# A change to a kernel

A Trainium2 kernel in Tile for eight cores. Each change is traced through the code before it is run; then its result is given, and at the end why.

## The inputs

From the reference program:

~~~python
kernel_name = 'mk_xattn_seq_d2_seqx_r2_5af85a'
~~~

The reference program's inputs, by name, type and shape, before any split over the cores:

~~~text
x: bfloat16 [16, 256, 512]
ctx_1024: bfloat16 [16, 256, 512]
L0_xattn_ln1_g: bfloat16 [512]
L0_xattn_ln1_b: bfloat16 [512]
L0_xattn_ln2_g: bfloat16 [512]
L0_xattn_ln2_b: bfloat16 [512]
L0_xattn_ln3_g: bfloat16 [512]
L0_xattn_ln3_b: bfloat16 [512]
L0_xattn_a1_wq: bfloat16 [512, 512]
L0_xattn_a1_wk: bfloat16 [512, 512]
L0_xattn_a1_wv: bfloat16 [512, 512]
L0_xattn_a1_wo: bfloat16 [512, 512]
L0_xattn_a1_bo: bfloat16 [512]
L0_xattn_a2_wq: bfloat16 [512, 512]
L0_xattn_a2_wk: bfloat16 [512, 512]
L0_xattn_a2_wv: bfloat16 [512, 512]
L0_xattn_a2_wo: bfloat16 [512, 512]
L0_xattn_a2_bo: bfloat16 [512]
L0_xattn_ff_w1: bfloat16 [512, 4096]
L0_xattn_ff_b1: bfloat16 [4096]
L0_xattn_ff_w2: bfloat16 [2048, 512]
L0_xattn_ff_b2: bfloat16 [512]
L0_xattn_d_q1: bfloat16 [1]
L0_xattn_d_k1: bfloat16 [1]
L0_xattn_d_v1: bfloat16 [1]
L0_xattn_d_w1: bfloat16 [1]
L0_xattn_d_q2: bfloat16 [1]
L0_xattn_d_k2: bfloat16 [1]
L0_xattn_d_v2: bfloat16 [1]
L0_xattn_d_w2: bfloat16 [1]
L1_xattn_ln1_w: bfloat16 [512]
L1_xattn_ln1_b: bfloat16 [512]
L1_xattn_ln2_w: bfloat16 [512]
L1_xattn_ln2_b: bfloat16 [512]
L1_xattn_Wq: bfloat16 [512, 512]
L1_xattn_bq: bfloat16 [512]
L1_xattn_Wk: bfloat16 [512, 512]
L1_xattn_bk: bfloat16 [512]
L1_xattn_Wv: bfloat16 [512, 512]
L1_xattn_bv: bfloat16 [512]
~~~

## The kernel

This version passes the check below.

~~~python
import concourse.tile as tile
from concourse import mybir
from concourse.masks import make_identity
from concourse.kernels.custom_comms.mesh import tile_mesh_allgather_device
F32 = mybir.dt.float32
BF = mybir.dt.bfloat16
F16 = mybir.dt.float16
I8 = mybir.dt.int8
A = mybir.AluOpType
AF = mybir.ActivationFunctionType
AX = mybir.AxisListType
D = 512
N = 256
NB = 2
SCALE0 = 32 ** -0.5
MAGIC = 1024.0
def input_shard_spec():
    s = ("core_a", "core_b", "hbm")
    return {"x": (s, None, None), "ctx_1024": (s, None, None)}
def kernel(tc, ins, outs):
    nc = tc.nc
    I = {k.replace("L0_xattn_", "a_").replace("L1_xattn_", "l_"): v for k, v in ins.items()}
    out = outs[0]
    with (
        tc.sbuf_pool(name="const", bufs=1) as cp,
        tc.sbuf_pool(name="work", bufs=2) as wp,
        tc.sbuf_pool(name="soft", bufs=3) as sp,
        tc.psum_pool(name="psS", bufs=2) as psS,
        tc.psum_pool(name="psM", bufs=2) as psM,
        tc.psum_pool(name="psA", bufs=1) as psA,
        tc.psum_pool(name="psT", bufs=1) as psT,
    ):
        def load_w(name, ncols=D, rows=D, tag=None):
            k = rows // 128
            t = cp.tile([128, k, ncols], BF, name=name, tag=tag or name)
            nc.sync.dma_start(out=t[:], in_=I[name][:, :].rearrange("(k p) n -> p k n", p=128))
            return t
        def load_T(ap, cols, name):
            t = cp.tile([128, D // 128, cols], BF, name=name)
            nc.sync.dma_start_transpose(t[:], ap)
            return t
        x0 = []
        for b in range(NB):
            t = cp.tile([128, 2, D], BF, name=f"x0_{b}")
            nc.sync.dma_start(out=t[:], in_=I["x"][b, :, :].rearrange("(t p) d -> p t d", p=128))
            x0.append(t)
        rows = ["a_ln1_g", "a_ln1_b", "a_ln2_g", "a_ln2_b", "a_ln3_g", "a_ln3_b",
                "l_ln1_w", "l_ln1_b", "l_ln2_w", "l_ln2_b", "l_bq", "l_bk"]
        prow = cp.tile([80, 128], BF, name="prow")
        for i, nme in enumerate(rows):
            nc.scalar.dma_start(out=prow[4 * i:4 * i + 4, :], in_=I[nme][:].rearrange("(c p) -> c p", p=128))
        nc.scalar.dma_start(out=prow[48:80, :], in_=I["a_ff_b1"][:].rearrange("(c p) -> c p", p=128))
        dn = ["a_d_q1", "a_d_k1", "a_d_v1", "a_d_w1", "a_d_q2", "a_d_k2", "a_d_v2", "a_d_w2"]
        drow = cp.tile([1, 8], BF, name="drow")
        for i, nme in enumerate(dn):
            nc.scalar.dma_start(out=drow[0:1, i:i + 1], in_=I[nme][None, :])
        wq1, wk1, wv1 = load_w("a_a1_wq"), load_w("a_a1_wk"), load_w("a_a1_wv")
        ctx0 = []
        for b in range(NB):
            t = cp.tile([128, 2, D], BF, name=f"ctx_{b}")
            nc.sync.dma_start(out=t[:], in_=I["ctx_1024"][b, :, :].rearrange("(t p) d -> p t d", p=128))
            ctx0.append(t)
        ctxT = load_T(I["ctx_1024"][:, :, :].rearrange("b n d -> (b n) d"), NB * N, "ctxT")
        wk2, wv2, wo1, wq2 = load_w("a_a2_wk"), load_w("a_a2_wv"), load_w("a_a1_wo"), load_w("a_a2_wq")
        wkL = load_T(I["l_Wk"][:, :], D, "wkL")
        wvL = load_T(I["l_Wv"][:, :], D, "wvL")
        wqL = load_T(I["l_Wq"][:, :], D, "wqL")
        wo2 = load_w("a_a2_wo")
        w1 = load_w("a_ff_w1", ncols=4096, tag="big")
        w2 = load_w("a_ff_w2", rows=2048)
        ident = cp.tile([128, 128], BF, name="ident")
        make_identity(nc, ident[:])
        ones1 = cp.tile([1, 128], BF, name="ones1")
        nc.vector.memset(ones1[:], 1.0)
        m1024 = cp.tile([128, 1], BF, name="m1024")
        nc.vector.memset(m1024[:], -MAGIC)
        mhalf = cp.tile([128, 2], F32, name="mhalf")
        nc.vector.memset(mhalf[:], -0.5)
        epsc = cp.tile([128, 2], F32, name="epsc")
        nc.vector.memset(epsc[:], 1e-5)
        pc_ps = psT.tile([128, 80], BF, name="tp")
        nc.tensor.transpose(pc_ps[:], prow[:], ident[0:80, 0:80])
        pc = cp.tile([128, 80], F32, name="pc")
        nc.vector.tensor_copy(pc[:], pc_ps[:])
        col = {nme: pc[:, 4 * i:4 * i + 4] for i, nme in enumerate(rows)}
        b1 = pc[:, 48:80]
        dps = psM.tile([128, 8], F32, name="mm")
        nc.tensor.matmul(dps[:], ones1[:], drow[:], start=True, stop=True)
        dd = cp.tile([128, 8], F32, name="dd")
        nc.vector.tensor_copy(dd[:], dps[:])
        dinv = cp.tile([128, 8], F32, name="dinv")
        nc.vector.reciprocal(dinv[:], dd[:])
        sc = cp.tile([128, 2], F32, name="sc")
        nsc = cp.tile([128, 2], F32, name="nsc")
        dwv = cp.tile([128, 2], F32, name="dwv")
        for i in range(2):
            o = 4 * i
            nc.vector.tensor_scalar(sc[:, i:i + 1], dd[:, o:o + 1], dd[:, o + 1:o + 2], SCALE0, A.mult, A.mult)
            nc.vector.tensor_scalar(nsc[:, i:i + 1], sc[:, i:i + 1], -1.0, None, A.mult)
            nc.vector.tensor_scalar(dwv[:, i:i + 1], dd[:, o + 2:o + 3], dd[:, o + 3:o + 4], None, A.mult)
        bc = {}
        for nme in ("a_a1_bo", "a_a2_bo", "a_ff_b2", "l_bv"):
            t = cp.tile([128, D], BF, name="bc_" + nme)
            nc.scalar.dma_start(out=t[:], in_=I[nme][None, :].to_broadcast([128, D]))
            bc[nme] = t
        def ln_T(xt, g, bb, name):
            st = wp.tile([128, 2, 6], F32, name="st")
            mv = wp.tile([128, 2, 2], F32, name="mv")
            rs = wp.tile([128, 2], F32, name="rs")
            for t in range(2):
                nc.vector.bn_stats(st[:, t, :], xt[:, t, :])
            for t in range(2):
                nc.vector.bn_aggr(mv[:, t, :], st[:, t, :])
            nc.gpsimd.tensor_tensor(rs[:], mv[:, :, 1], epsc[:], A.add)
            nc.gpsimd.tensor_tensor(rs[:], rs[:], mhalf[:], A.pow)
            hn = wp.tile([128, 2, D], BF, name="hn")
            for t in range(2):
                nc.vector.tensor_scalar(hn[:, t, :], xt[:, t, :], mv[:, t, 0:1], rs[:, t:t + 1], A.subtract, A.mult)
            ps = psT.tile([128, 4, N], BF, name="tp")
            hT = wp.tile([128, 4, N], BF, name=name, tag="hT", bufs=3)
            for c in range(4):
                for t in range(2):
                    nc.tensor.transpose(ps[:, c, t * 128:(t + 1) * 128], hn[:, t, c * 128:(c + 1) * 128], ident[:])
            for c in range(4):
                nc.vector.tensor_scalar(hT[:, c, :], ps[:, c, :], g[:, c:c + 1], bb[:, c:c + 1], A.mult, A.add)
            return hT
        def proj_T(hT, w, evac):
            for m2 in range(2):
                ps = psM.tile([128, 2, N], F32, name="mm")
                for mm in range(2):
                    m = 2 * m2 + mm
                    for k in range(4):
                        nc.tensor.matmul(ps[:, mm, :], w[:, k, m * 128:(m + 1) * 128], hT[:, k, :],
                                         start=(k == 0), stop=(k == 3))
                evac(m2, ps)
        def proj_N(hT, w, evac):
            for t in range(2):
                ps = psM.tile([128, D], F32, name="mm")
                for k in range(4):
                    nc.tensor.matmul(ps[:], hT[:, k, t * 128:(t + 1) * 128], w[:, k, :],
                                     start=(k == 0), stop=(k == 3))
                evac(t, ps)
        def quant_to(dst, dcol, eng):
            def f(i, ps):
                q8 = wp.tile([128, 512], I8, name="q8", bufs=4)
                src = ps[:] if len(ps.shape) == 2 else ps[:].rearrange("p a b -> p (a b)")
                if eng == "v":
                    nc.vector.tensor_scalar(q8[:], src, dinv[:, dcol:dcol + 1], None, A.mult)
                else:
                    nc.scalar.activation(q8[:], src, AF.Copy, scale=dinv[:, dcol:dcol + 1])
                nc.gpsimd.tensor_copy(dst(i), q8[:])
            return f
        def q_proj(hT, w, dcol, name, eng):
            qT = wp.tile([128, 4, N], BF, name=name, tag=name[0] + "T", bufs=3 if name[0] == "q" else 4)
            proj_T(hT, w, quant_to(lambda i: qT[:, 2 * i:2 * i + 2, :].rearrange("p a b -> p (a b)"), dcol, eng))
            return qT
        def v_proj(hT, w, dcol, name, eng):
            v = wp.tile([128, 2, D], BF, name=name, tag="v", bufs=4)
            proj_N(hT, w, quant_to(lambda i: v[:, i, :], dcol, eng))
            cps = psA.tile([128, 4], F32, name="ao")
            for g in range(4):
                for kt in range(2):
                    nc.tensor.matmul(cps[:, g:g + 1], v[:, kt, g * 128:(g + 1) * 128], m1024[:],
                                     start=(kt == 0), stop=(kt == 1))
            cb = wp.tile([128, 4], F32, name=name + "cb")
            nc.vector.tensor_copy(cb[:], cps[:])
            return v, cb
        def attn0(qT, kT, v, cb, li):
            aoT = wp.tile([128, 4, N], BF, name="aoT")
            for g in range(4):
                e = sp.tile([128, 2, 4, N], F16, name="e", bufs=2)
                sums = sp.tile([128, 2, 4], F32, name="sums")
                r = sp.tile([128, 2, 4], F32, name="r")
                for pr in range(2):
                    S = psS.tile([128, 2, 2, N], F32, name="S")
                    for qt in range(2):
                        for j in range(2):
                            ro = 32 * (2 * pr + j)
                            nc.tensor.matmul(S[:, j, qt, :], qT[ro:ro + 32, g, qt * 128:(qt + 1) * 128],
                                             kT[ro:ro + 32, g, :], start=True, stop=True)
                    mx = sp.tile([128, 2, 2], F32, name="mx")
                    nm = sp.tile([128, 2, 2], F32, name="nm")
                    nc.vector.tensor_reduce(mx[:], S[:], AX.X, A.max)
                    nc.gpsimd.tensor_scalar(nm[:], mx[:], nsc[:, li:li + 1], 0.0, A.mult, A.add)
                    for j in range(2):
                        for qt in range(2):
                            h = 2 * pr + j
                            nc.scalar.activation(e[:, qt, h, :], S[:, j, qt, :], AF.Exp, bias=nm[:, j, qt:qt + 1],
                                                 scale=sc[:, li:li + 1], accum_out=sums[:, qt, h:h + 1])
                nc.vector.tensor_scalar(r[:], sums[:], dd[:, 4 * li + 3:4 * li + 4], None, A.mult)
                nc.vector.reciprocal(r[:], r[:])
                P = sp.tile([128, 2, 4, N], F16, name="P", bufs=2)
                for qt in range(2):
                    for h in range(4):
                        nc.vector.tensor_scalar(P[:, qt, h, :], e[:, qt, h, :], r[:, qt, h:h + 1], MAGIC, A.mult, A.add)
                PT = sp.tile([128, 8, N], F16, name="PT", bufs=2)
                for qt in range(2):
                    flat = P[:, qt, :, :].rearrange("p a b -> p (a b)")
                    nc.vector.tensor_scalar(flat, flat, MAGIC + 255.0, None, A.min)
                    nc.sync.dma_start_transpose(PT[:, :, qt * 128:(qt + 1) * 128], flat)
                ao = psA.tile([128, N], F32, name="ao")
                for kt in range(2):
                    for h in range(4):
                        nc.tensor.matmul(ao[32 * h:32 * h + 32, :], v[:, kt, g * 128 + 32 * h:g * 128 + 32 * h + 32],
                                         PT[:, 2 * h + kt, :], start=(kt == 0), stop=(kt == 1),
                                         tile_position=(0, 32 * h))
                nc.vector.tensor_scalar(aoT[:, g, :], ao[:], cb[:, g:g + 1], dwv[:, li:li + 1], A.add, A.mult)
            return aoT
        def bias_res(xt, bname):
            xb = wp.tile([128, 2, D], F32, name="xb")
            for t in range(2):
                nc.gpsimd.tensor_tensor(xb[:, t, :], xt[:, t, :], bc[bname][:], A.add)
            return xb
        def o_proj(aoT, wo, xb, name):
            x1 = wp.tile([128, 2, D], F32, name=name, tag="xr", bufs=3)
            proj_N(aoT, wo, lambda t, ps: nc.vector.tensor_tensor(x1[:, t, :], ps[:], xb[:, t, :], A.add))
            return x1
        def ffn(hT, xb, name):
            act = wp.tile([128, 16, N], BF, name="act", bufs=1)
            for hc in range(16):
                ps = psM.tile([128, 2, N], F32, name="mm")
                for s in (1, 0):
                    for k in range(4):
                        o = s * 2048 + hc * 128
                        nc.tensor.matmul(ps[:, s, :], w1[:, k, o:o + 128], hT[:, k, :], start=(k == 0), stop=(k == 3))
                gl = wp.tile([128, N], BF, name="gl", bufs=4)
                nc.scalar.activation(gl[:], ps[:, 1, :], AF.Gelu, bias=b1[:, 16 + hc:17 + hc])
                nc.vector.scalar_tensor_tensor(act[:, hc, :], ps[:, 0, :], b1[:, hc:hc + 1], gl[:], A.add, A.mult)
            x3 = wp.tile([128, 2, D], F32, name=name, tag="xr", bufs=3)
            for t in range(2):
                ps = psM.tile([128, D], F32, name="mm")
                for hc in range(16):
                    nc.tensor.matmul(ps[:], act[:, hc, t * 128:(t + 1) * 128], w2[:, hc, :],
                                     start=(hc == 0), stop=(hc == 15))
                nc.vector.tensor_tensor(x3[:, t, :], ps[:], xb[:, t, :], A.add)
            return x3
        mine = cp.tile([128, NB, 2, D], BF, name="mine")
        def qk_L(hT, w, bcol, name):
            qT = wp.tile([128, 4, N], BF, name=name, tag=name[0] + "T", bufs=3 if name[0] == "q" else 4)
            def ev(i, ps):
                for mm in range(2):
                    m = 2 * i + mm
                    nc.vector.tensor_scalar(qT[:, m, :], ps[:, mm, :], bcol[:, m:m + 1], None, A.add)
            proj_T(hT, w, ev)
            return qT
        def v_L(hT, name):
            v = wp.tile([128, 2, D], BF, name=name, tag="v", bufs=4)
            proj_N(hT, wvL, lambda t, ps: nc.scalar.activation(v[:, t, :], ps[:], AF.Copy))
            return v
        def attnL(qT, kT, v, xb, b):
            for c in range(4):
                S = psS.tile([128, 2, 2, N], F32, name="S")
                for qt in range(2):
                    for j in range(2):
                        ro = 64 * j
                        nc.tensor.matmul(S[:, j, qt, :], qT[ro:ro + 64, c, qt * 128:(qt + 1) * 128],
                                         kT[ro:ro + 64, c, :], start=True, stop=True)
                mx = sp.tile([128, 2, 2], F32, name="mx")
                nm = sp.tile([128, 2, 2], F32, name="nm")
                nc.vector.tensor_reduce(mx[:], S[:], AX.X, A.max)
                nc.gpsimd.tensor_scalar(nm[:], mx[:], -0.125, 0.0, A.mult, A.add)
                e = sp.tile([128, 2, 2, N], BF, name="eL", tag="e", bufs=2)
                sums = sp.tile([128, 2, 2], F32, name="sumsL")
                r = sp.tile([128, 2, 2], F32, name="rL")
                for j in range(2):
                    for qt in range(2):
                        nc.scalar.activation(e[:, qt, j, :], S[:, j, qt, :], AF.Exp, bias=nm[:, j, qt:qt + 1],
                                             scale=0.125, accum_out=sums[:, qt, j:j + 1])
                nc.vector.reciprocal(r[:], sums[:])
                tp = psT.tile([128, 2, 2, N], BF, name="tp")
                for j in range(2):
                    for kt in range(2):
                        for qt in range(2):
                            nc.tensor.transpose(tp[:, j, kt, qt * 128:(qt + 1) * 128],
                                                e[:, qt, j, kt * 128:(kt + 1) * 128], ident[:])
                eT = sp.tile([128, 2, 2, N], BF, name="eT", tag="PT", bufs=2)
                nc.vector.tensor_copy(eT[:].rearrange("p a b c -> p (a b c)"), tp[:].rearrange("p a b c -> p (a b c)"))
                o = psA.tile([128, 2, 2, 64], F32, name="ao")
                for qt in range(2):
                    for j in range(2):
                        for kt in range(2):
                            h = 2 * c + j
                            nc.tensor.matmul(o[:, qt, j, :], eT[:, j, kt, qt * 128:(qt + 1) * 128],
                                             v[:, kt, h * 64:(h + 1) * 64], start=(kt == 0), stop=(kt == 1))
                for qt in range(2):
                    for j in range(2):
                        h = 2 * c + j
                        nc.vector.scalar_tensor_tensor(mine[:, b, qt, h * 64:(h + 1) * 64], o[:, qt, j, :],
                                                       r[:, qt, j:j + 1], xb[:, qt, h * 64:(h + 1) * 64],
                                                       A.mult, A.add)
        def pre1(b):
            hT = ln_T(x0[b], col["a_ln1_g"], col["a_ln1_b"], "h1T")
            qT = q_proj(hT, wq1, 0, "q1T", "v")
            kT = q_proj(hT, wk1, 1, "k1T", "a")
            v, cb = v_proj(hT, wv1, 2, "v1", "a")
            return qT, kT, v, cb
        def kv2(b):
            hT = ctxT[:, :, b * N:(b + 1) * N]
            kT = q_proj(hT, wk2, 5, "k2T", "v")
            v, cb = v_proj(hT, wv2, 6, "v2", "a")
            return kT, v, cb
        def kvL(b):
            hT = ln_T(ctx0[b], col["l_ln2_w"], col["l_ln2_b"], "hcT")
            return qk_L(hT, wkL, col["l_bk"], "kLT"), v_L(hT, "vL")
        a1 = [None] * 2
        p1 = [None] * 2
        k2 = [None] * 2
        kl = [None] * 2
        q2 = [None] * 2
        x1 = [None] * 2
        a2 = [None] * 2
        x2 = [None] * 2
        def post1(b):
            x1[b] = o_proj(a1[b], wo1, bias_res(x0[b], "a_a1_bo"), "x1")
            hT = ln_T(x1[b], col["a_ln2_g"], col["a_ln2_b"], "h2T")
            q2[b] = q_proj(hT, wq2, 4, "q2T", "v")
        def post2(b):
            x2[b] = o_proj(a2[b], wo2, bias_res(x1[b], "a_a2_bo"), "x2")
            return ln_T(x2[b], col["a_ln3_g"], col["a_ln3_b"], "h3T")
        p1[0] = pre1(0)
        a1[0] = attn0(*p1[0], 0)
        p1[1] = pre1(1)
        k2[0] = kv2(0)
        k2[1] = kv2(1)
        a1[1] = attn0(*p1[1], 0)
        post1(0)
        kl[0] = kvL(0)
        kl[1] = kvL(1)
        a2[0] = attn0(q2[0], *k2[0], 1)
        post1(1)
        a2[1] = attn0(q2[1], *k2[1], 1)
        x3 = [None] * 2
        for b in range(2):
            h3 = post2(b)
            x3[b] = ffn(h3, bias_res(x2[b], "a_ff_b2"), "x3")
        for b in range(2):
            hT = ln_T(x3[b], col["l_ln1_w"], col["l_ln1_b"], "hLT")
            qT = qk_L(hT, wqL, col["l_bq"], "qLT")
            attnL(qT, *kl[b], bias_res(x3[b], "l_bv"), b)
        every = cp.tile([128, 8, NB * 2 * D], BF, name="every", tag="big")
        tile_mesh_allgather_device(tc, every[:], mine[:].rearrange("p b t d -> p (b t d)"), "R p f -> S p R f",
                                   replica_groups=[list(range(8))])
        for t in range(4):
            nc.sync.dma_start(
                out=out[:, :, :].rearrange("(r b) (t p) d -> p r (b t) d", r=8, t=2)[:, :, t, :],
                in_=every[:].rearrange("p r (t d) -> p r t d", t=4)[:, :, t, :])
~~~

## The check

Each version is built for the chip and then run in the instruction-level simulator with its race detector on. The run must end, and the outputs must be finite and agree with the reference within bounds. A version can fail by a data race, a semaphore race, a deadlock, NaN or inf, wrong values, a read of memory that it has not written, or a refusal by the build. The simulator fills memory that was never written with NaN and refuses most reads of bytes that still belong to an earlier tile. Tile gives a tile its slot at its first write; tiles of one tag take their slots in the order in which the code first writes them, while other ready work may be reordered; a deadlock over slots is found when the kernel is built.

## Change 1, to the kernel above

~~~diff
--- before.py
+++ after.py
@@ -6,6 +6,7 @@
 BF = mybir.dt.bfloat16
 F16 = mybir.dt.float16
 I8 = mybir.dt.int8
+I32 = mybir.dt.int32
 A = mybir.AluOpType
 AF = mybir.ActivationFunctionType
 AX = mybir.AxisListType
@@ -35,39 +36,56 @@
             t = cp.tile([128, k, ncols], BF, name=name, tag=tag or name)
             nc.sync.dma_start(out=t[:], in_=I[name][:, :].rearrange("(k p) n -> p k n", p=128))
             return t
-        def load_T(ap, cols, name):
-            t = cp.tile([128, D // 128, cols], BF, name=name)
+        def load_T(ap, cols, name, tag=None):
+            t = cp.tile([128, D // 128, cols], BF, name=name, tag=tag or name)
             nc.sync.dma_start_transpose(t[:], ap)
             return t
-        x0 = []
-        for b in range(NB):
-            t = cp.tile([128, 2, D], BF, name=f"x0_{b}")
-            nc.sync.dma_start(out=t[:], in_=I["x"][b, :, :].rearrange("(t p) d -> p t d", p=128))
-            x0.append(t)
-        rows = ["a_ln1_g", "a_ln1_b", "a_ln2_g", "a_ln2_b", "a_ln3_g", "a_ln3_b",
+        x0 = [cp.tile([128, 2, D], BF, name=f"x0_{b}") for b in range(NB)]
+        def load_x(b):
+            nc.sync.dma_start(out=x0[b][:], in_=I["x"][b, :, :].rearrange("(t p) d -> p t d", p=128))
+        early = ["a_ln1_g", "a_ln1_b"]
+        rows = ["a_ln2_g", "a_ln2_b", "a_ln3_g", "a_ln3_b",
                 "l_ln1_w", "l_ln1_b", "l_ln2_w", "l_ln2_b", "l_bq", "l_bk"]
-        prow = cp.tile([80, 128], BF, name="prow")
+        dn = ["a_d_q1", "a_d_k1", "a_d_v1", "a_d_w1", "a_d_q2", "a_d_k2", "a_d_v2", "a_d_w2"]
+        prow0 = cp.tile([8, 128], BF, name="prow0")
+        prow = cp.tile([72, 128], BF, name="prow")
+        drow = cp.tile([1, 8], BF, name="drow")
+        load_x(0)
+        for i, nme in enumerate(early):
+            nc.scalar.dma_start(out=prow0[4 * i:4 * i + 4, :], in_=I[nme][:].rearrange("(c p) -> c p", p=128))
+        wq1 = load_w("a_a1_wq")
+        load_x(1)
+        for i, nme in enumerate(dn):
+            nc.gpsimd.dma_start(out=drow[0:1, i:i + 1], in_=I[nme][None, :])
+        wk1, wv1 = load_w("a_a1_wk"), load_w("a_a1_wv")
         for i, nme in enumerate(rows):
-            nc.scalar.dma_start(out=prow[4 * i:4 * i + 4, :], in_=I[nme][:].rearrange("(c p) -> c p", p=128))
-        nc.scalar.dma_start(out=prow[48:80, :], in_=I["a_ff_b1"][:].rearrange("(c p) -> c p", p=128))
-        dn = ["a_d_q1", "a_d_k1", "a_d_v1", "a_d_w1", "a_d_q2", "a_d_k2", "a_d_v2", "a_d_w2"]
-        drow = cp.tile([1, 8], BF, name="drow")
-        for i, nme in enumerate(dn):
-            nc.scalar.dma_start(out=drow[0:1, i:i + 1], in_=I[nme][None, :])
-        wq1, wk1, wv1 = load_w("a_a1_wq"), load_w("a_a1_wk"), load_w("a_a1_wv")
+            nc.gpsimd.dma_start(out=prow[4 * i:4 * i + 4, :], in_=I[nme][:].rearrange("(c p) -> c p", p=128))
+        nc.gpsimd.dma_start(out=prow[40:72, :], in_=I["a_ff_b1"][:].rearrange("(c p) -> c p", p=128))
+        ctxT = load_T(I["ctx_1024"][:, :, :].rearrange("b n d -> (b n) d"), NB * N, "ctxT")
+        wk2, wv2 = load_w("a_a2_wk"), load_w("a_a2_wv")
+        bc = {}
+        for nme in ("a_a1_bo", "a_a2_bo", "a_ff_b2", "l_bv"):
+            t = cp.tile([128, D], BF, name="bc_" + nme)
+            nc.gpsimd.dma_start(out=t[:], in_=I[nme][None, :].to_broadcast([128, D]))
+            bc[nme] = t
+        wo1, wq2 = load_w("a_a1_wo"), load_w("a_a2_wq")
+        wkL = load_T(I["l_Wk"][:, :], D, "wkL")
+        wvL = load_T(I["l_Wv"][:, :], D, "wvL")
         ctx0 = []
         for b in range(NB):
             t = cp.tile([128, 2, D], BF, name=f"ctx_{b}")
             nc.sync.dma_start(out=t[:], in_=I["ctx_1024"][b, :, :].rearrange("(t p) d -> p t d", p=128))
             ctx0.append(t)
-        ctxT = load_T(I["ctx_1024"][:, :, :].rearrange("b n d -> (b n) d"), NB * N, "ctxT")
-        wk2, wv2, wo1, wq2 = load_w("a_a2_wk"), load_w("a_a2_wv"), load_w("a_a1_wo"), load_w("a_a2_wq")
-        wkL = load_T(I["l_Wk"][:, :], D, "wkL")
-        wvL = load_T(I["l_Wv"][:, :], D, "wvL")
-        wqL = load_T(I["l_Wq"][:, :], D, "wqL")
-        wo2 = load_w("a_a2_wo")
-        w1 = load_w("a_ff_w1", ncols=4096, tag="big")
-        w2 = load_w("a_ff_w2", rows=2048)
+        w1 = []
+        for i in range(2):
+            t = cp.tile([128, 2, 4096], BF, name=f"w1_{i}", tag=f"big{i}")
+            nc.sync.dma_start(out=t[:], in_=I["a_ff_w1"][256 * i:256 * i + 256, :].rearrange("(k p) n -> p k n", p=128))
+            w1.append(t)
+        w2 = [cp.tile([128, 4, D], BF, name=f"w2_{i}", tag=f"w2_{i}" if i else "a_a1_wv") for i in range(4)]
+        def load_w2(i):
+            nc.sync.dma_start(out=w2[i][:], in_=I["a_ff_w2"][512 * i:512 * i + 512, :].rearrange("(k p) n -> p k n", p=128))
+        for i in range(1, 4):
+            load_w2(i)
         ident = cp.tile([128, 128], BF, name="ident")
         make_identity(nc, ident[:])
         ones1 = cp.tile([1, 128], BF, name="ones1")
@@ -78,12 +96,18 @@
         nc.vector.memset(mhalf[:], -0.5)
         epsc = cp.tile([128, 2], F32, name="epsc")
         nc.vector.memset(epsc[:], 1e-5)
-        pc_ps = psT.tile([128, 80], BF, name="tp")
-        nc.tensor.transpose(pc_ps[:], prow[:], ident[0:80, 0:80])
-        pc = cp.tile([128, 80], F32, name="pc")
-        nc.vector.tensor_copy(pc[:], pc_ps[:])
-        col = {nme: pc[:, 4 * i:4 * i + 4] for i, nme in enumerate(rows)}
-        b1 = pc[:, 48:80]
+        pc0_ps = psT.tile([128, 8], BF, name="tp")
+        nc.tensor.transpose(pc0_ps[:], prow0[:], ident[0:8, 0:8])
+        pc0 = cp.tile([128, 8], F32, name="pc0")
+        nc.vector.tensor_copy(pc0[:], pc0_ps[:])
+        pc = cp.tile([128, 72], F32, name="pc")
+        col = {nme: pc0[:, 4 * i:4 * i + 4] for i, nme in enumerate(early)}
+        col.update({nme: pc[:, 4 * i:4 * i + 4] for i, nme in enumerate(rows)})
+        b1 = pc[:, 40:72]
+        def late_params():
+            pc_ps = psT.tile([128, 72], BF, name="tp")
+            nc.tensor.transpose(pc_ps[:], prow[:], ident[0:72, 0:72])
+            nc.vector.tensor_copy(pc[:], pc_ps[:])
         dps = psM.tile([128, 8], F32, name="mm")
         nc.tensor.matmul(dps[:], ones1[:], drow[:], start=True, stop=True)
         dd = cp.tile([128, 8], F32, name="dd")
@@ -98,12 +122,20 @@
             nc.vector.tensor_scalar(sc[:, i:i + 1], dd[:, o:o + 1], dd[:, o + 1:o + 2], SCALE0, A.mult, A.mult)
             nc.vector.tensor_scalar(nsc[:, i:i + 1], sc[:, i:i + 1], -1.0, None, A.mult)
             nc.vector.tensor_scalar(dwv[:, i:i + 1], dd[:, o + 2:o + 3], dd[:, o + 3:o + 4], None, A.mult)
-        bc = {}
-        for nme in ("a_a1_bo", "a_a2_bo", "a_ff_b2", "l_bv"):
-            t = cp.tile([128, D], BF, name="bc_" + nme)
-            nc.scalar.dma_start(out=t[:], in_=I[nme][None, :].to_broadcast([128, D]))
-            bc[nme] = t
-        def ln_T(xt, g, bb, name):
+        fl = cp.tile([128, 8], F32, name="fl")
+        for i in range(2):
+            nc.vector.tensor_scalar(fl[:, 2 * i:2 * i + 1], sc[:, i:i + 1], nsc[:, i:i + 1], 32.0 * 128 * 128, A.max, A.mult)
+            nc.vector.tensor_scalar(fl[:, 2 * i:2 * i + 1], fl[:, 2 * i:2 * i + 1], 60.0, None, A.is_le)
+            nc.vector.tensor_scalar(fl[:, 2 * i + 1:2 * i + 2], dd[:, 4 * i + 3:4 * i + 4], 254.5, 1.0, A.mult, A.is_ge)
+        nc.vector.tensor_tensor(fl[:, 4:6], fl[:, 0:2], fl[:, 2:4], A.mult)
+        fi = cp.tile([128, 1], I32, name="fi")
+        nc.vector.tensor_tensor(fi[:], fl[:, 4:5], fl[:, 5:6], A.mult)
+        def sreg(name, ap):
+            r = nc.scalar.alloc_register(name)
+            nc.scalar.reg_load(r, ap.bitcast(I32))
+            return r
+        rsc = [sreg(f"rsc{i}", sc[0:1, i:i + 1]) for i in range(2)]
+        def ln_T(xt, g, bb, name, hT=None):
             st = wp.tile([128, 2, 6], F32, name="st")
             mv = wp.tile([128, 2, 2], F32, name="mv")
             rs = wp.tile([128, 2], F32, name="rs")
@@ -111,13 +143,13 @@
                 nc.vector.bn_stats(st[:, t, :], xt[:, t, :])
             for t in range(2):
                 nc.vector.bn_aggr(mv[:, t, :], st[:, t, :])
-            nc.gpsimd.tensor_tensor(rs[:], mv[:, :, 1], epsc[:], A.add)
-            nc.gpsimd.tensor_tensor(rs[:], rs[:], mhalf[:], A.pow)
+            nc.vector.tensor_scalar(rs[:], mv[:, :, 1], 1e-5, -0.5, A.add, A.pow)
             hn = wp.tile([128, 2, D], BF, name="hn")
             for t in range(2):
                 nc.vector.tensor_scalar(hn[:, t, :], xt[:, t, :], mv[:, t, 0:1], rs[:, t:t + 1], A.subtract, A.mult)
             ps = psT.tile([128, 4, N], BF, name="tp")
-            hT = wp.tile([128, 4, N], BF, name=name, tag="hT", bufs=3)
+            if hT is None:
+                hT = wp.tile([128, 4, N], BF, name=name, tag="hT", bufs=2)
             for c in range(4):
                 for t in range(2):
                     nc.tensor.transpose(ps[:, c, t * 128:(t + 1) * 128], hn[:, t, c * 128:(c + 1) * 128], ident[:])
@@ -151,7 +183,7 @@
                 nc.gpsimd.tensor_copy(dst(i), q8[:])
             return f
         def q_proj(hT, w, dcol, name, eng):
-            qT = wp.tile([128, 4, N], BF, name=name, tag=name[0] + "T", bufs=3 if name[0] == "q" else 4)
+            qT = wp.tile([128, 4, N], BF, name=name, tag=name[0] + "T", bufs=2 if name[0] == "q" else 4)
             proj_T(hT, w, quant_to(lambda i: qT[:, 2 * i:2 * i + 2, :].rearrange("p a b -> p (a b)"), dcol, eng))
             return qT
         def v_proj(hT, w, dcol, name, eng):
@@ -165,10 +197,10 @@
             cb = wp.tile([128, 4], F32, name=name + "cb")
             nc.vector.tensor_copy(cb[:], cps[:])
             return v, cb
-        def attn0(qT, kT, v, cb, li):
+        def attn0(qT, kT, v, cb, li, fast):
             aoT = wp.tile([128, 4, N], BF, name="aoT")
             for g in range(4):
-                e = sp.tile([128, 2, 4, N], F16, name="e", bufs=2)
+                e = sp.tile([128, 2, 4, N], BF if fast else F16, name="e", bufs=3)
                 sums = sp.tile([128, 2, 4], F32, name="sums")
                 r = sp.tile([128, 2, 4], F32, name="r")
                 for pr in range(2):
@@ -178,25 +210,30 @@
                             ro = 32 * (2 * pr + j)
                             nc.tensor.matmul(S[:, j, qt, :], qT[ro:ro + 32, g, qt * 128:(qt + 1) * 128],
                                              kT[ro:ro + 32, g, :], start=True, stop=True)
-                    mx = sp.tile([128, 2, 2], F32, name="mx")
-                    nm = sp.tile([128, 2, 2], F32, name="nm")
-                    nc.vector.tensor_reduce(mx[:], S[:], AX.X, A.max)
-                    nc.gpsimd.tensor_scalar(nm[:], mx[:], nsc[:, li:li + 1], 0.0, A.mult, A.add)
+                    if not fast:
+                        mx = sp.tile([128, 2, 2], F32, name="mx")
+                        nm = sp.tile([128, 2, 2], F32, name="nm")
+                        nc.vector.tensor_reduce(mx[:], S[:], AX.X, A.max)
+                        nc.vector.tensor_scalar(nm[:], mx[:], nsc[:, li:li + 1], None, A.mult)
                     for j in range(2):
                         for qt in range(2):
                             h = 2 * pr + j
-                            nc.scalar.activation(e[:, qt, h, :], S[:, j, qt, :], AF.Exp, bias=nm[:, j, qt:qt + 1],
-                                                 scale=sc[:, li:li + 1], accum_out=sums[:, qt, h:h + 1])
+                            if fast:
+                                nc.scalar.activation(e[:, qt, h, :], S[:, j, qt, :], AF.Exp, scale=rsc[li],
+                                                     accum_out=sums[:, qt, h:h + 1])
+                            else:
+                                nc.scalar.activation(e[:, qt, h, :], S[:, j, qt, :], AF.Exp, bias=nm[:, j, qt:qt + 1],
+                                                     scale=sc[:, li:li + 1], accum_out=sums[:, qt, h:h + 1])
                 nc.vector.tensor_scalar(r[:], sums[:], dd[:, 4 * li + 3:4 * li + 4], None, A.mult)
                 nc.vector.reciprocal(r[:], r[:])
                 P = sp.tile([128, 2, 4, N], F16, name="P", bufs=2)
+                PT = sp.tile([128, 8, N], F16, name="PT", bufs=3)
                 for qt in range(2):
                     for h in range(4):
                         nc.vector.tensor_scalar(P[:, qt, h, :], e[:, qt, h, :], r[:, qt, h:h + 1], MAGIC, A.mult, A.add)
-                PT = sp.tile([128, 8, N], F16, name="PT", bufs=2)
-                for qt in range(2):
                     flat = P[:, qt, :, :].rearrange("p a b -> p (a b)")
-                    nc.vector.tensor_scalar(flat, flat, MAGIC + 255.0, None, A.min)
+                    if not fast:
+                        nc.vector.tensor_scalar(flat, flat, MAGIC + 255.0, MAGIC, A.min, A.max)
                     nc.sync.dma_start_transpose(PT[:, :, qt * 128:(qt + 1) * 128], flat)
                 ao = psA.tile([128, N], F32, name="ao")
                 for kt in range(2):
@@ -211,40 +248,44 @@
             for t in range(2):
                 nc.gpsimd.tensor_tensor(xb[:, t, :], xt[:, t, :], bc[bname][:], A.add)
             return xb
-        def o_proj(aoT, wo, xb, name):
-            x1 = wp.tile([128, 2, D], F32, name=name, tag="xr", bufs=3)
+        def o_proj(aoT, wo, xb, name, x1=None):
+            if x1 is None:
+                x1 = wp.tile([128, 2, D], F32, name=name, tag="xr", bufs=2)
             proj_N(aoT, wo, lambda t, ps: nc.vector.tensor_tensor(x1[:, t, :], ps[:], xb[:, t, :], A.add))
             return x1
-        def ffn(hT, xb, name):
-            act = wp.tile([128, 16, N], BF, name="act", bufs=1)
+        def ffn_up(hT, b):
+            act = [sp.tile([128, 8, N], BF, name=f"act{b}{i}", tag="eP"[b], bufs=(3, 2)[b]) for i in range(2)]
             for hc in range(16):
                 ps = psM.tile([128, 2, N], F32, name="mm")
                 for s in (1, 0):
                     for k in range(4):
                         o = s * 2048 + hc * 128
-                        nc.tensor.matmul(ps[:, s, :], w1[:, k, o:o + 128], hT[:, k, :], start=(k == 0), stop=(k == 3))
+                        nc.tensor.matmul(ps[:, s, :], w1[k // 2][:, k % 2, o:o + 128], hT[:, k, :],
+                                         start=(k == 0), stop=(k == 3))
                 gl = wp.tile([128, N], BF, name="gl", bufs=4)
                 nc.scalar.activation(gl[:], ps[:, 1, :], AF.Gelu, bias=b1[:, 16 + hc:17 + hc])
-                nc.vector.scalar_tensor_tensor(act[:, hc, :], ps[:, 0, :], b1[:, hc:hc + 1], gl[:], A.add, A.mult)
-            x3 = wp.tile([128, 2, D], F32, name=name, tag="xr", bufs=3)
+                nc.vector.scalar_tensor_tensor(act[hc // 8][:, hc % 8, :], ps[:, 0, :], b1[:, hc:hc + 1], gl[:], A.add, A.mult)
+            return act
+        def ffn_down(act, xb, name):
+            x3 = wp.tile([128, 2, D], F32, name=name, tag="xr", bufs=2)
             for t in range(2):
                 ps = psM.tile([128, D], F32, name="mm")
                 for hc in range(16):
-                    nc.tensor.matmul(ps[:], act[:, hc, t * 128:(t + 1) * 128], w2[:, hc, :],
+                    nc.tensor.matmul(ps[:], act[hc // 8][:, hc % 8, t * 128:(t + 1) * 128], w2[hc // 4][:, hc % 4, :],
                                      start=(hc == 0), stop=(hc == 15))
                 nc.vector.tensor_tensor(x3[:, t, :], ps[:], xb[:, t, :], A.add)
             return x3
-        mine = cp.tile([128, NB, 2, D], BF, name="mine")
-        def qk_L(hT, w, bcol, name):
-            qT = wp.tile([128, 4, N], BF, name=name, tag=name[0] + "T", bufs=3 if name[0] == "q" else 4)
+        mine = [cp.tile([128, 2, D], BF, name=f"mine{b}", tag=f"x0_{b}") for b in range(NB)]
+        def qk_L(hT, w, bcol, name, qT=None):
+            if qT is None:
+                qT = wp.tile([128, 4, N], BF, name=name, tag=name[0] + "T", bufs=2 if name[0] == "q" else 4)
             def ev(i, ps):
                 for mm in range(2):
                     m = 2 * i + mm
                     nc.vector.tensor_scalar(qT[:, m, :], ps[:, mm, :], bcol[:, m:m + 1], None, A.add)
             proj_T(hT, w, ev)
             return qT
-        def v_L(hT, name):
-            v = wp.tile([128, 2, D], BF, name=name, tag="v", bufs=4)
+        def v_L(hT, v):
             proj_N(hT, wvL, lambda t, ps: nc.scalar.activation(v[:, t, :], ps[:], AF.Copy))
             return v
         def attnL(qT, kT, v, xb, b):
@@ -258,8 +299,8 @@
                 mx = sp.tile([128, 2, 2], F32, name="mx")
                 nm = sp.tile([128, 2, 2], F32, name="nm")
                 nc.vector.tensor_reduce(mx[:], S[:], AX.X, A.max)
-                nc.gpsimd.tensor_scalar(nm[:], mx[:], -0.125, 0.0, A.mult, A.add)
-                e = sp.tile([128, 2, 2, N], BF, name="eL", tag="e", bufs=2)
+                nc.vector.tensor_scalar(nm[:], mx[:], -0.125, None, A.mult)
+                e = sp.tile([128, 2, 2, N], BF, name="eL", tag="PT", bufs=3)
                 sums = sp.tile([128, 2, 2], F32, name="sumsL")
                 r = sp.tile([128, 2, 2], F32, name="rL")
                 for j in range(2):
@@ -273,7 +314,7 @@
                         for qt in range(2):
                             nc.tensor.transpose(tp[:, j, kt, qt * 128:(qt + 1) * 128],
                                                 e[:, qt, j, kt * 128:(kt + 1) * 128], ident[:])
-                eT = sp.tile([128, 2, 2, N], BF, name="eT", tag="PT", bufs=2)
+                eT = sp.tile([128, 2, 2, N], BF, name="eT", bufs=2)
                 nc.vector.tensor_copy(eT[:].rearrange("p a b c -> p (a b c)"), tp[:].rearrange("p a b c -> p (a b c)"))
                 o = psA.tile([128, 2, 2, 64], F32, name="ao")
                 for qt in range(2):
@@ -285,7 +326,7 @@
                 for qt in range(2):
                     for j in range(2):
                         h = 2 * c + j
-                        nc.vector.scalar_tensor_tensor(mine[:, b, qt, h * 64:(h + 1) * 64], o[:, qt, j, :],
+                        nc.vector.scalar_tensor_tensor(mine[b][:, qt, h * 64:(h + 1) * 64], o[:, qt, j, :],
                                                        r[:, qt, j:j + 1], xb[:, qt, h * 64:(h + 1) * 64],
                                                        A.mult, A.add)
         def pre1(b):
@@ -301,46 +342,59 @@
             return kT, v, cb
         def kvL(b):
             hT = ln_T(ctx0[b], col["l_ln2_w"], col["l_ln2_b"], "hcT")
-            return qk_L(hT, wkL, col["l_bk"], "kLT"), v_L(hT, "vL")
+            qk_L(hT, wkL, col["l_bk"], "kLT", kl[b][0])
+            v_L(hT, kl[b][1])
         a1 = [None] * 2
         p1 = [None] * 2
         k2 = [None] * 2
-        kl = [None] * 2
+        kl = [(cp.tile([128, 4, N], BF, name=f"kLT{b}"), cp.tile([128, 2, D], BF, name=f"vL{b}")) for b in range(NB)]
         q2 = [None] * 2
         x1 = [None] * 2
         a2 = [None] * 2
-        x2 = [None] * 2
+        x2 = [cp.tile([128, 2, D], F32, name=f"x2_{b}") for b in range(NB)]
         def post1(b):
             x1[b] = o_proj(a1[b], wo1, bias_res(x0[b], "a_a1_bo"), "x1")
             hT = ln_T(x1[b], col["a_ln2_g"], col["a_ln2_b"], "h2T")
             q2[b] = q_proj(hT, wq2, 4, "q2T", "v")
         def post2(b):
-            x2[b] = o_proj(a2[b], wo2, bias_res(x1[b], "a_a2_bo"), "x2")
-            return ln_T(x2[b], col["a_ln3_g"], col["a_ln3_b"], "h3T")
+            o_proj(a2[b], wo2, bias_res(x1[b], "a_a2_bo"), "x2", x2[b])
+            ln_T(x2[b], col["a_ln3_g"], col["a_ln3_b"], "h3T", h3[b])
+        h3 = [cp.tile([128, 4, N], BF, name=f"h3T{b}") for b in range(NB)]
         p1[0] = pre1(0)
-        a1[0] = attn0(*p1[0], 0)
+        late_params()
+        flag = nc.values_load(fi[0:1, 0:1], min_val=0, max_val=1)
         p1[1] = pre1(1)
-        k2[0] = kv2(0)
-        k2[1] = kv2(1)
-        a1[1] = attn0(*p1[1], 0)
-        post1(0)
-        kl[0] = kvL(0)
-        kl[1] = kvL(1)
-        a2[0] = attn0(q2[0], *k2[0], 1)
-        post1(1)
-        a2[1] = attn0(q2[1], *k2[1], 1)
+        def arm(fast):
+            for b in range(2):
+                a1[b] = attn0(*p1[b], 0, fast)
+                k2[b] = kv2(b)
+                post1(b)
+            for b in range(2):
+                kvL(b)
+            for b in range(2):
+                a2[b] = attn0(q2[b], *k2[b], 1, fast)
+                post2(b)
+        wqL = load_T(I["l_Wq"][:, :], D, "wqL", tag="a_a1_wq")
+        wo2 = load_w("a_a2_wo", tag="a_a1_wk")
+        load_w2(0)
+        with tc.If(flag == 1) as cmp:
+            arm(True)
+        with cmp.Else():
+            arm(False)
+        x3 = [None] * 2
+        xb3 = [bias_res(x2[b], "a_ff_b2") for b in range(2)]
+        act = [ffn_up(h3[b], b) for b in range(2)]
         x3 = [None] * 2
         for b in range(2):
-            h3 = post2(b)
-            x3[b] = ffn(h3, bias_res(x2[b], "a_ff_b2"), "x3")
+            x3[b] = ffn_down(act[b], xb3[b], "x3")
         for b in range(2):
             hT = ln_T(x3[b], col["l_ln1_w"], col["l_ln1_b"], "hLT")
             qT = qk_L(hT, wqL, col["l_bq"], "qLT")
             attnL(qT, *kl[b], bias_res(x3[b], "l_bv"), b)
-        every = cp.tile([128, 8, NB * 2 * D], BF, name="every", tag="big")
-        tile_mesh_allgather_device(tc, every[:], mine[:].rearrange("p b t d -> p (b t d)"), "R p f -> S p R f",
-                                   replica_groups=[list(range(8))])
-        for t in range(4):
-            nc.sync.dma_start(
-                out=out[:, :, :].rearrange("(r b) (t p) d -> p r (b t) d", r=8, t=2)[:, :, t, :],
-                in_=every[:].rearrange("p r (t d) -> p r t d", t=4)[:, :, t, :])
+            every = cp.tile([128, 8, 2 * D], BF, name=f"every{b}", tag=f"big{b}")
+            tile_mesh_allgather_device(tc, every[:], mine[b][:].rearrange("p t d -> p (t d)"), "R p f -> S p R f",
+                                       replica_groups=[list(range(8))])
+            for t in range(2):
+                nc.sync.dma_start(
+                    out=out[:, :, :].rearrange("(r b) (t p) d -> p r (b t) d", r=8, t=2)[:, :, 2 * b + t, :],
+                    in_=every[:].rearrange("p r (t d) -> p r t d", t=2)[:, :, t, :])
~~~

### Trace

1. Hunks in order.
- I32 is added, and `load_T` gains a tag.
- Loads are reordered: `prow` is split into `prow0` [8,128] and `prow` [72,128], and small loads move to gpsimd.
- w1 becomes two 16 KiB tiles, tags big0 and big1. w2 becomes four tiles, `w2[0]` on tag a_a1_wv.
- `pc0` and `late_params` replace the single `pc`.
- `fl`, `fi` and registers `rsc` are new.
- `ln_T` uses a vector pow; hT drops to 2 slots.
- qT drops from 3 slots to 2; kT and v stay at 4.
- `attn0` gains `fast`; e and PT get 3 slots.
- `ffn` is split, with act on tags e and P.
- `mine` takes the x0 tags, while kl, x2 and h3 become const tiles.
- The middle moves into `arm`, traced once under `tc.If` and once under `Else`.
- The gather is done once per b.

2. Parameters. `early` fills rows 0..7 of `prow0`, and the transpose uses `ident[0:8, 0:8]`. `rows` has ten names, so rows 0..39, then b_1 at 40..71, matching `b1 = pc[:, 40:72]`. `pre1` reads only a_ln1 columns, from `pc0`. `pc` is written by `late_params()` before `arm`, whose `post1` and `kvL` read it first. Every column has a writer.

3. Flag arithmetic. `fl` column 2i holds |sc|·524288 ≤ 60 as 0 or 1, and 2i+1 holds dw·254.5 ≥ 1. `fl[:, 4:6]` multiplies columns 0,1 by 2,3, and `fi` multiplies 4 by 5, so all four tests are joined. Columns 6 and 7 are never read. With the flag set, the scaled score lies within ±60 (32 products of at most 128·128). BF holds e^60, and the sum of 256 such values fits fp32. P is at most 1024 + 254.5, so omitting the clamp is harmless there, and F16 still rounds to integers. Negative dw gives flag 0. The values hold up.

4. Operands. `scale=rsc[li]` is a register loaded on the scalar engine from `sc[0:1, i:i+1]` as raw 32 bits. The consumer is also scalar and reads fp32 bits. Whether the builder takes a raw register there is not printed. The vector `A.add, A.pow` has fp32 SBUF operands; the Trainium skill does not say whether the vector ALU has pow. No refusal follows from the lines.

5. Space, since totals are close. Const large tiles in KiB: x0 4, wq1/wk1/wv1 12, ctxT 4, wk2/wv2 8, bc 4, wo1/wq2 8, wkL/wvL 8, ctx 4, w1 32, w2[1..3] 12, kl 8, x2 8, h3 4: 116. Work: hn 4, hT 4, q8 2, qT 4, kT 8, v 8, aoT 4, xb 8, xr 8, gl 2: 52. Soft: e 12, P 8, PT 12, eT 4: 36. These make 204 KiB = 208896 bytes. Small tiles padded to 32 bytes: const about 1730 (ident, ones1, prow and prow0 256 each, pc 288, the rest 32 each), work (64 + 4·32)·2 = 384, soft 6·32·3 = 576. The total is near 211590 bytes, against about 208 KiB, the usable amount in the Trainium skill's "SBUF — State Buffer" page. It fits narrowly, short of any scratch inside the gather, which is not printed. PSUM: S 2·2 banks, mm 2, ao 1, tp 1: eight.

6. Reused const slots. `wqL` on a_a1_wq is written after `pre1(1)`, the last reader of wq1; likewise wo2 and `w2[0]`. Although `w2[0]` is created early, its first write is `load_w2(0)`, after wv1's last read. `mine[b]` is first written in `attnL`, after both arms' reads of `x0[b]`. `every{b}` takes big{b} after both `ffn_up` calls. Orders agree with the tag rule.

7. Now the tags used inside the arms. Which tiles come from outside and are read in both arms? `p1[b]` holds q1T, k1T, v1 and cb, written by `pre1` before the If. `arm(True)` reads them through `attn0(*p1[b], 0, fast)`, and `arm(False)` reads the same tiles again.

Tile's release of a tile depends on all its accessors, and those include the Else readers. The Else instructions cannot be interleaved into the If block.

kT, 4 slots: k1T[0], k1T[1] are held through both arms. The first arm takes the other two for k2T[0] and k2T[1]; their accessors end in that arm, so the Else arm takes the same two. It fits exactly. The v tag is the same: 2 + 2. v1cb has 2 held in 2 slots, and v2cb is a separate tag.

8. qT, `bufs=2 if name[0] == "q" else 4`. Before the If: q1T[0] takes slot 0, q1T[1] slot 1. In `arm(True)`, b=0: `attn0` reads q1T[0], `kv2(0)` runs, then `post1(0)` reaches `q2[b] = q_proj(hT, wq2, 4, "q2T", "v")`. That is tag qT, the third tile, whose first write is `quant_to`'s `nc.gpsimd.tensor_copy(dst(i), q8[:])`. It needs a free slot.

Could slot 0 be free? Only if q1T[0] is released after the first arm's reads. Its readers also include `nc.tensor.matmul(S[:, j, qt, :], qT[ro:ro + 32, ...` traced under Else, after the whole first arm. Slot 1 is q1T[1], read in both arms too. So q2T[0] waits for a release that waits for the Else block, which follows the If block containing q2T[0]. That is a cycle, unless the builder splits a release per arm; no printed line shows such a split.

9. Do other tags in the arm have this shape? aoT (2): a1[b] is consumed by `post1(b)` before the next need. xr (2): x1[0], x1[1], both created and last read within an arm, since x2 is const. xb, e, P, PT and hT: all local to an arm. h1T is read only in `pre1`. Only qT is short, by the slot removed in this change: with three, q2T[0] would take one, but q2T[1] needs another while q2T[0] is held until `a2[0]`.

10. Remaining places. `act` takes two e slots for b=0 and two P slots for b=1, both live until `ffn_down`, within 3 and 2. `attnL`'s eL on PT has 3 slots. Index maps: `w1[k // 2][:, k % 2, ...]` covers rows 256·i, and `w2[hc // 4][:, hc % 4]` rows 512·i; both match. The output index `2 * b + t` covers 0..3. The second gather's handshake is inside an unprinted callee.

11. Weighing. Values, parameters, output indices and space close. The qT tag does not: two q1T tiles live into the Else arm while the If arm demands a third slot. If releases depend on every accessor, this is met at build on every schedule, ahead of any run. The remaining doubt is whether the builder handles releases across arms separately. The forecast is a slot deadlock found when the kernel is built.

Verdict before the run: it deadlocks (chance of passing: 40 in 100).

### Result

The version deadlocked.

~~~text
concourse.bass_interp.DeadlockException: Deadlock detected!
Tile q2T_745 (needed by I-757, InstTensorCopy from kernel.py::183) is waiting for a slot of tag 'qT' of pool 'work' (bufs=2); all of that tag's slots are held by q1T_266, q1T_386.
If the tiles on a line above must be live at the same time, raise bufs= for their tag or give some of them another tag.
Core 0, ins I-1057, InstTensorCopy from kernel.py::183 deadlocked waiting for instruction I-757, InstTensorCopy from kernel.py::183 to start in instruction I-1057
Core 0, ins I-1069, InstTensorCopy from kernel.py::183 deadlocked waiting for instruction I-757, InstTensorCopy from kernel.py::183 to start in instruction I-1069
Core 0, ins I-1193, InstMatmult from kernel.py::211 deadlocked waiting for instruction I-757, InstTensorCopy from kernel.py::183 to complete in instruction I-1193
Core 0, ins I-1194, InstMatmult from kernel.py::211 deadlocked waiting for instruction I-757, InstTensorCopy from kernel.py::183 to complete in instruction I-1194
Core 0, ins I-1194, InstMatmult from kernel.py::211 deadlocked waiting for instruction I-1193, InstMatmult from kernel.py::211 to start in instruction I-1194
Core 0, ins I-1195, InstMatmult from kernel.py::211 deadlocked waiting for instruction I-1193, InstMatmult from kernel.py::211 to start in instruction I-1195
Core 0, ins I-1196, InstMatmult from kernel.py::211 deadlocked waiting for instruction I-1194, Ins
~~~

## Trying a fix

Step 8 found this fault: q2T_745 is its q2T[0], I-757 the copy at line 183, q1T_266 and q1T_386 the holders. Both q2T tiles need storage inside an arm; `h3[b]` has their shape and is idle until `post2(b)`, whereas two more qT slots would overrun step 5's total.

~~~diff
--- before.py
+++ after.py
@@ -183,6 +183,7 @@
                 nc.gpsimd.tensor_copy(dst(i), q8[:])
             return f
-        def q_proj(hT, w, dcol, name, eng):
-            qT = wp.tile([128, 4, N], BF, name=name, tag=name[0] + "T", bufs=2 if name[0] == "q" else 4)
+        def q_proj(hT, w, dcol, name, eng, qT=None):
+            if qT is None:
+                qT = wp.tile([128, 4, N], BF, name=name, tag=name[0] + "T", bufs=2 if name[0] == "q" else 4)
             proj_T(hT, w, quant_to(lambda i: qT[:, 2 * i:2 * i + 2, :].rearrange("p a b -> p (a b)"), dcol, eng))
             return qT
@@ -356,5 +357,5 @@
             x1[b] = o_proj(a1[b], wo1, bias_res(x0[b], "a_a1_bo"), "x1")
             hT = ln_T(x1[b], col["a_ln2_g"], col["a_ln2_b"], "h2T")
-            q2[b] = q_proj(hT, wq2, 4, "q2T", "v")
+            q2[b] = q_proj(hT, wq2, 4, "q2T", "v", h3[b])
         def post2(b):
             o_proj(a2[b], wo2, bias_res(x1[b], "a_a2_bo"), "x2", x2[b])
~~~

With q2T off the tag, qT holds only two q1T tiles, then two qLT tiles after the join. `post2(b)` rewrites `h3[b]` only after the second `attn0` has read it, a dependency Tile tracks, and no byte is added. kT and v still fit exactly at four. What remains is risk hidden so far: the register scale, BF rounding of `e`, and two gathers in succession. These weigh less than the closed deadlock. Chance of passing: 77 in 100.

The patched version stopped with an error in the simulator.

~~~text
concourse.bass_interp.WorkerFailure: Worker process crashed during simulation: 1 (exit code 1), 2 (exit code 1), 3 (exit code 1), 4 (exit code 1), 5 (exit code 1), 7 (exit code 1), 8 (exit code 1)
Worker 1 raised NotImplementedError: DVE TensorScalarPtr wait:S[DVE_88]>=8 out=[dt.float32@rs_243_set:[[2, 128], [1, 2]]] in=[dt.float32@mv_242_set+1:[[4, 128], [2, 2]], 0.00001, -0.5] op0=AluOpType.add reverse0=False op1=AluOpType.pow reverse1=False apply_transpose=False is_tensor_scalar_addr=False is_scalar_tensor_tensor=False is_tensor_tensor_scan=False negate_second_output=False  update:S[DVE_88]++1 layer=timed_kernel: pow has no VectorE implementation on trn2 (neuron-cc rejects it); use GpSimd
(The other workers' errors are in this exception's `raised`, and on stderr.)
~~~

### A second try, on top of the first

The slot deadlock is gone: the patched version passed the build, and a fault it hid now shows. The message names a DVE instruction that reads `mv_242_set`, writes `rs_243_set` and uses op0 add with 0.00001 and op1 pow with -0.5. That is `nc.vector.tensor_scalar(rs[:], mv[:, :, 1], 1e-5, -0.5, A.add, A.pow)` in `ln_T`, which change 1 put in place of two gpsimd instructions. The message states that pow has no VectorE implementation on trn2 and points to GpSimd, so step 4's open question about pow is answered. A repair can compute the same reciprocal root on the Pool engine. The earlier pair did so and passed; its operands `epsc` and `mhalf` are still allocated and set. This is the only printed `A.pow`, and every layer norm goes through it.

~~~diff
--- before.py
+++ after.py
@@ -144,5 +144,6 @@
             for t in range(2):
                 nc.vector.bn_aggr(mv[:, t, :], st[:, t, :])
-            nc.vector.tensor_scalar(rs[:], mv[:, :, 1], 1e-5, -0.5, A.add, A.pow)
+            nc.gpsimd.tensor_tensor(rs[:], mv[:, :, 1], epsc[:], A.add)
+            nc.gpsimd.tensor_tensor(rs[:], rs[:], mhalf[:], A.pow)
             hn = wp.tile([128, 2, D], BF, name="hn")
             for t in range(2):
~~~

The two restored lines ran in the kernel that passed, on tiles that the failing version still sets before the first `ln_T`, so the pow refusal closes and no byte or slot is added. Simulation stopped at an early layer norm, so the register scale in `attn0`, the branch on `flag`, the BF rounding of `e` and the two gathers in succession remain untested. The register scale and the second gather weigh most. Chance of passing: 72 in 100.

The patched version passed the check.

The run confirms both repairs together, in the simulator and not on a chip. The first run had already shown the slot deadlock gone with q2T in `h3[b]`. The patch cures both faults. The order on `h3[b]` is one that the data already required, from `attn0` to `post2(b)`. Given up is the move of the power to VectorE. The value of `flag` is not printed, so neither arm's numerics are proven alone.

## Why change 1 failed

The rule that decides the case is the build's own, and the message bears it out: a slot is released only after every accessor of its tile, and readers traced under `Else` count, although they come after the whole If block. The need inside one arm was four tiles of tag qT, and two slots were there. Before the change the code was straight-line with three slots, and q1T[0] was last read before `post1(0)`.

The second fault has its own rule, which the simulator's message states: pow has no VectorE implementation on trn2, and neuron-cc rejects it. Before the change `ln_T` computed the power on Pool, from `epsc` and `mhalf`.

On a chip. The build stops while the instructions are being ordered, so no program exists and nothing reaches a chip.

The trace in hindsight. The forecast was right, and step 8 decided it.

Step 9's "Only qT is short, by the slot removed in this change" is false: the need is four against two, so it is short by two, while one was removed. The same step's remark on three slots agrees with four.

Step 5's "about 1730" recounts to 1696, and the total to 211552; the conclusion stands, and two more slots of 2 KiB would have passed the limit of about 208 KiB. The gather's scratch there rested on lines not printed.

Step 3's "P is at most 1024 + 254.5" leaves out the BF rounding of `e`: `sums` adds the fp32 results, so a stored `e` can exceed its own sum by nearly 1 in 256. The bound becomes just under 1024 + 255.5, which F16 still rounds to at most 1024 + 255, so omitting the clamp stays harmless.

The result settles the doubt about a per-arm release: none came in time. Step 4's "No refusal follows from the lines" left the vector pow open, and the run of the first try answered it with a refusal. The first try's forecast did not list pow among the remaining risks. The patched version keeps the raw register as `scale` and passed, so the build takes it.

To carry over. When code is moved into an If/Else, count every tile made before the branch that either arm or the code after the join still reads as held through the first arm, then add the tiles that this arm needs in the same tag at once. Compare that total with `bufs`, particularly where the same change lowers it. A deadlock at build hides every fault that only a run can show, so an operation moved to another engine still has to be checked there.
